# A change to a kernel

A Trainium2 kernel in raw Bass. Each change is traced through the code before it is run; then its result is given, and at the end why.

## The inputs

From the reference program:

~~~python
kernel_name = 'mk_seq_preln_d1_jaxref_r8_05b1f2'
~~~

The reference program's inputs, by name, type and shape:

~~~text
L0_attn_x: float32 [2, 2048, 256]
L0_attn_wq: float32 [256, 256]
L0_attn_wk: float32 [256, 256]
L0_attn_wv: float32 [256, 256]
L0_attn_wo: float32 [256, 256]
L0_attn_fq1_w: float32 [16, 16]
L0_attn_fq1_b: float32 [16]
L0_attn_fq2_w: float32 [16, 16]
L0_attn_fq2_b: float32 [16]
L0_attn_fk1_w: float32 [16, 16]
L0_attn_fk1_b: float32 [16]
L0_attn_fk2_w: float32 [16, 16]
L0_attn_fk2_b: float32 [16]
L0_attn_norm_w: float32 [16]
L0_ffn_w_router: float32 [256, 32]
L0_ffn_corr_bias: float32 [32]
L0_ffn_gate_w: float32 [32, 256, 176]
L0_ffn_up_w: float32 [32, 256, 176]
L0_ffn_down_w: float32 [32, 176, 256]
L0_ffn_sh_gate_w: float32 [256, 352]
L0_ffn_sh_up_w: float32 [256, 352]
L0_ffn_sh_down_w: float32 [352, 256]
~~~

## The kernel

This version passes the check below. Parts that the changes do not touch are left out, as marked.

~~~python
from contextlib import ExitStack
import numpy as np
import concourse.bass as bass
from concourse import mybir
F32 = mybir.dt.float32
BF16 = mybir.dt.bfloat16
I32 = mybir.dt.int32
U32 = mybir.dt.uint32
ALU = mybir.AluOpType
ACT = mybir.ActivationFunctionType
AX_X = mybir.AxisListType.X
P = 128
B, L, D = 2, 2048, 256
T = B * L
H, DK = 16, 16
KD = D // P
PAIRS = H // 2
SPAN = 256
ST = SPAN // P
QK_ORDER = (2, 3, 0, 1)
NSPAN = L // SPAN
E, M, TOPK, G, TOPK_G = 32, 176, 6, 8, 4
# ... lines 23 to 27 left out
REGION = T + P
ROW = D + 1
NROWS = E * REGION + P
NTILES = (T * TOPK + E * (P - 1)) // P
UNROLL = 8
SLOTS = 4
NT = -(-NTILES // UNROLL) * UNROLL
# ... lines 35 to 39 left out
FREE = 1
# ... lines 41 to 43 left out
ROUTE_NAMES = ("next_row", "cbias", "rows_d", "scattered", "passed",
# ... lines 45 to 49 left out
def moe_block_kernel(nc, x, wq, wk, wv, wo, fq1_w, fq1_b, fq2_w, fq2_b, fk1_w, fk1_b, fk2_w, fk2_b,
                     norm_w, w_router, corr_bias, gate_w, up_w, down_w, sh_gate_w, sh_up_w,
                     sh_down_w, out):
    rows_d = nc.dram_tensor("rows_d", [NROWS, ROW], F32)
    x2nT_d = nc.dram_tensor("x2nT_d", [P, KD, T], F32)
    acc_d = [nc.dram_tensor(f"acc{n}_d", [T + P, D], F32) for n in range(2)]
    with ExitStack() as ctx:
        def sb(name, shape, dt=F32, stack=ctx):
            return stack.enter_context(nc.sbuf_tensor(name, shape, dt))
        def sem(name):
            return ctx.enter_context(nc.semaphore(name))
        def sems(name, n=2):
            return [sem(f"{name}{k}") for k in range(n)]
        ident = sb("ident", [P, P])
# ... lines 64 to 67 left out
        shd = sb("shd", [P, 3, D])
        next_row = sb("next_row", [P, E])
        first_row = sb("first_row", [P, E])
        zeros = sb("zeros", [P, D])
# ... lines 72 to 74 left out
        scattered = sems("scattered")
        gu_loaded = sem("gu_loaded")
        sh_loaded = sem("sh_loaded")
        xs_loaded = sems("xs_loaded")
        router_cols = sem("router_cols")
        passed = sem("passed")
# ... lines 81 to 105 left out
        xp = [sb(f"xp{b}", [P, ST, ROW]) for b in range(B)]
        score_made = sem("score_made")
        route_step = sem("route_step")
        chosen_made = sem("chosen_made")
        rank_ready = sem("rank_ready")
        slots_made = sem("slots_made")
        rank_read = sem("rank_read")
        dispatched = sems("dispatched")
        id_made = sems("id_made")
        zeroed = sem("zeroed")
        have = locals()
        route = {name: have[name] for name in ROUTE_NAMES}
        phase_a(nc, ctx, sb, sem, sems, locals())
        phase_b(nc, ctx, sb, sem, sems, locals())
# ... lines 120 to 124 left out
def apart(eng, sem, value, passed):
    eng.wait_ge(sem, value)
    eng.sem_inc(passed, 1)
def routing(nc, dve, R, pr, j):
    k0 = 0
    def step(ins):
# ... lines 131 to 133 left out
        apart(dve, R["route_step"], ROUTE_LINKS * j + (SETUP_LINKS + k0), R["passed"])
    def group_scores():
        dve.wait_ge(R["score_made"], FREE + j + 1)
# ... lines 137 to 157 left out
    def pick_experts():
# ... lines 159 to 161 left out
        step(nc.vector.tensor_copy(R["epick"][:, :, 0:TOPK], R["etop"][:, :, 0:TOPK]))
# ... lines 163 to 166 left out
    def find_rows():
# ... lines 168 to 174 left out
        for b in range(B):
            dve.wait_ge(R["dispatched"][b], FREE + j)
# ... lines 177 to 180 left out
        dve.wait_ge(R["rank_read"], FREE + j + 1)
# ... lines 182 to 188 left out
        for before in range(n):
            nc.tensor.matmul(dst, R["onesb"][:], R["chosen"][:, before, :], start=False, stop=(before == n - 1))
    for n in range(NB):
        ins = nc.tensor.matmul(pr[:, NB * E:(NB + 1) * E], R["onesb"][:], R["chosen"][:, n, :],
                               start=(n == 0), stop=(n == NB - 1))
    ins.then_inc(R["rank_ready"], 1)
def dispatch(pool, R, j):
    apart(pool, R["slots_made"], j + 1, R["passed"])
    for b in range(B):
        apart(pool, R["id_made"][b], j + 1, R["passed"])
        for t in range(ST):
            for k in range(TOPK):
                pool.indirect_dma_start(
                    R["rows_d"][:, :],
                    bass.IndirectOffsetOnAxis(ap=R["slots"][:, b * ST + t, k:k + 1], axis=0),
                    R["xp"][b][:, t, :], None).then_inc(R["scattered"][b], 16)
    for b in range(B):
        apart(pool, R["scattered"][b], 16 * ST * TOPK * (j + 1), R["dispatched"][b])
def phase_a(nc, ctx, sb, sem, sems, g):
    x, acc_d, x2nT_d = g["x"], g["acc_d"], g["x2nT_d"]
    ident, wgu, wr, next_row, first_row, zeros = (
        g[k] for k in ("ident", "wgu", "wr", "next_row", "first_row", "zeros"))
    gu_loaded, sh_loaded, router_cols, passed = (
        g[k] for k in ("gu_loaded", "sh_loaded", "router_cols", "passed"))
    R, zeroed = g["route"], g["zeroed"]
    tri, onesb, ids, xp, id_made, score, score_made, rank_read, dispatched = (
        R[k] for k in ("tri", "onesb", "ids", "xp", "id_made", "score", "score_made", "rank_read", "dispatched"))
    with ExitStack() as own:
        def t2(name, shape, dt=F32):
            return [sb(f"{name}{b}", shape, dt, own) for b in range(2)]
        def t1(name, shape, dt=F32):
            return sb(name, shape, dt, own)
        ones128 = t1("ones128", [P, P])
        hblock = t1("hblock", [P, 8, DK])
        kvmask = t1("kvmask", [P, P])
        hmean = t1("hmean", [P, P])
        cmask = t1("cmask", [P, P])
        head_on = t1("head_on", [P, 8])
        eps_col = t1("eps_col", [P, 1])
        first_i = t1("first_i", [P, E], I32)
        rep16 = t1("rep16", [DK, 8, DK])
        f4 = t1("f4", [DK, 69])
        rep = t1("rep", [P, 69])
        wqk = t1("wqk", [P, 4, KD, D])
        wvT = t1("wvT", [P, KD, D])
        woT = t1("woT", [P, KD, D])
        xt = t2("xt", [P, ST, D])
        xr = t2("xr", [P, ST, D])
# ... lines 237 to 242 left out
        spare = t1("spare", [P, 1])
        a1 = t1("a1", [P, 2, SPAN])
# ... lines 245 to 258 left out
        x2 = t2("x2", [P, ST, D])
# ... lines 260 to 268 left out
        attn_loaded = sem("attn_loaded")
        const_step = sem("const_step")
        consts_made = sem("consts_made")
        setup_pe = sem("setup_pe")
        setup_dve = sem("setup_dve")
        xr_loaded = sems("xr_loaded")
        x_loaded, x_stats, x_aggr, x_std, xn_made = (
            sems(n) for n in ("x_loaded", "x_stats", "x_aggr", "x_std", "xn_made"))
        x_rstd, x2_rstd = (sem(n) for n in ("x_rstd", "x2_rstd"))
        sq_made, ms_ready, ostd_made, orstd_made = (sem(n) for n in ("sq_made", "ms_ready", "ostd_made", "orstd_made"))
        xt_turned, xnT_made, proj_ready, a1_made, q_made = (
            sems(n) for n in ("xt_turned", "xnT_made", "proj_ready", "a1_made", "q_made"))
        qz_made = sems("qz_made")
        v_ready, vz_made, kt_ready, ktok_made = (
            sems(n) for n in ("v_ready", "vz_made", "kt_ready", "ktok_made"))
        s_ready = sem("s_ready")
        s_masked = sem("s_masked")
        kv_ready, kvm_made, o_ready, oT_made = (sems(n) for n in ("kv_ready", "kvm_made", "o_ready", "oT_made"))
        y_ready, x2_made, x2_stored, x2_stats, x2_aggr, x2_std, xp_made = (
            sems(n) for n in ("y_ready", "x2_made", "x2_stored", "x2_stats", "x2_aggr", "x2_std",
                              "xp_made"))
        x2t_turned, x2nT_made, x2nT_stored = (
            sems(n) for n in ("x2t_turned", "x2nT_made", "x2nT_stored"))
        logit_ready = sem("logit_ready")
        block = own.enter_context(nc.Block())
        def span(ap, b, i):
            return ap[bass.ds(b * L + i * SPAN, SPAN), :].rearrange("(t p) d -> p t d", p=P)
# ... lines 296 to 298 left out
        def _(sp):
            for n, w in enumerate((g["wq"], g["wk"], g["wv"], g["wo"])):
                sp.dma_start(nat[:, n, :, :], w.rearrange("(r p) d -> p r d", p=P)).then_inc(attn_loaded, 16)
            for n, w in enumerate((g["fq1_w"], g["fq2_w"], g["fk1_w"], g["fk2_w"])):
                sp.dma_start(f4[:, n * DK:(n + 1) * DK], w).then_inc(attn_loaded, 16)
            for n, v in enumerate((g["fq1_b"], g["fq2_b"], g["fk1_b"], g["fk2_b"], g["norm_w"])):
                sp.dma_start(f4[:, 64 + n:65 + n], v.unsqueeze(1)).then_inc(attn_loaded, 16)
            sp.dma_start(R["cbias"][:], g["corr_bias"].partition_broadcast(P)).then_inc(attn_loaded, 16)
            sp.dma_start(wr[:], g["w_router"].rearrange("(k p) e -> p k e", p=P)).then_inc(attn_loaded, 16)
            def load_experts(i):
                for k in range(KD):
                    for w, at in ((g["gate_w"], 0), (g["up_w"], M + 1)):
                        sp.dma_start(wgu[:, bass.ds(i * (E // NSPAN), E // NSPAN), k, at:at + M],
                                      w[bass.ds(i * (E // NSPAN), E // NSPAN), k * P:(k + 1) * P, :].rearrange(
                                          "e p m -> p e m")).then_inc(gu_loaded, 16)
            def next_input(j):
                for b in range(B):
                    sp.wait_ge(xt_turned[b], FREE + j)
                    sp.dma_start(xt[b][:], span(x_rows, b, j)).then_inc(x_loaded[b], 16)
            def one_span(i, last):
                load_experts(i)
                for b in range(B):
                    sp.wait_ge(x2_made[b], FREE + i)
                    sp.dma_start(xr[b][:], span(x_rows, b, i)).then_inc(xr_loaded[b], 16)
                if not last:
                    next_input(i + 1)
                for b in range(B):
                    sp.wait_ge(x2_made[b], FREE + i + 1)
                    sp.dma_start(span(acc_d[1], b, i), x2[b][:]).then_inc(x2_stored[b], 16)
                for b in range(B):
                    apart(sp, x2nT_made[b], FREE + i + 1, passed)
                    sp.dma_start(x2nT_d[:, :, bass.ds(b * L + i * SPAN, SPAN)], x2nT[b][:])\
                      .then_inc(x2nT_stored[b], 16)
            next_input(0)
            sp.wait_ge(consts_made, 1)
            for n in range(2):
                sp.dma_start(acc_d[n][T:T + P, :], zeros[:]).then_inc(zeroed, 16)
            with sp.Fori(0, NSPAN - 1) as i:
                one_span(i, False)
            for b in range(B):
                sp.wait_ge(x2nT_stored[b], FREE + 16 * (NSPAN - 1))
            sp.dma_start(g["xs0"][:], x2nT_d[:, :, 0:SP_TOK]).then_inc(g["xs_loaded"][0], 16)
            one_span(NSPAN - 1, True)
            sp.wait_ge(gu_loaded, 16 * 4 * NSPAN)
            sp.wait_ge(zeroed, 32)
            for b in range(B):
                sp.wait_ge(x2_stored[b], FREE + 16 * NSPAN)
                sp.wait_ge(x2nT_stored[b], FREE + 16 * NSPAN)
        @block.gpsimd
        def _(pool):
            for free in (*xt_turned, *x2_made, *x2nT_stored, *x2_stored, *dispatched, *x2nT_made, score_made, rank_read, *oT_made):
                pool.sem_inc(free, FREE)
# ... lines 351 to 359 left out
            link(pool.memset(ident[:], 0.0))
            keep(ident[:], [[-1, P]], 0, 1, ALU.not_equal, 1.0)
# ... lines 362 to 387 left out
            with pool.Fori(1, NSPAN) as i:
                spread_q(i)
                dispatch(pool, R, i - 1)
            for b in range(B):
                pool.wait_ge(R["scattered"][b], 16 * ST * TOPK * (NSPAN - 1))
        @block.scalar
        def _(act):
# ... lines 395 to 407 left out
            def input_turned(j):
                for b in range(B):
                    act.wait_ge(xt_turned[b], FREE + j + 1)
# ... lines 411 to 430 left out
            def squares(i, u):
                b, t = u % 2, u // 2
                act.wait_ge(o_ready[b], ST * i + t + 1)
                if t == 0:
                    act.wait_ge(x2nT_stored[b], FREE + 16 * i)
# ... lines 436 to 443 left out
            def one_span(i, last):
# ... lines 445 to 481 left out
                for b in range(B):
                    act.wait_ge(x2t_turned[b], i + 1)
                    act.wait_ge(oT_made[b], FREE + i + 1)
# ... lines 485 to 489 left out
                nc.scalar.activation(spare[:], eps_col[:], ACT.Sqrt).then_inc(passed, 1)
# ... lines 491 to 495 left out
            with act.Fori(0, NSPAN - 1) as i:
                one_span(i, False)
            one_span(NSPAN - 1, True)
        @block.vector
        def _(dve):
# ... lines 501 to 507 left out
            link(nc.vector.tensor_copy(rep16[:], bc(ident[0:DK, 0:DK], 1, 8)))
# ... lines 509 to 527 left out
            def layer_stats(src, ready, st, m, stats, aggr, b, i):
# ... lines 529 to 531 left out
                for t in range(ST):
                    apart(dve, stats[b], ST * i + t + 1, passed)
# ... lines 534 to 572 left out
            def one_span(i, first, last):
                parts = [lambda: None] * 4 if first else routing(nc, dve, R, pr, i - 1)
# ... lines 575 to 605 left out
                for b in range(B):
                    dve.wait_ge(y_ready[b], i + 1)
                    dve.wait_ge(xr_loaded[b], 16 * i + 16)
                    dve.wait_ge(x2_stored[b], FREE + 16 * i)
                    nc.vector.tensor_tensor(x2[b][:], pg[:, 2 + b, :].rearrange("p (t d) -> p t d", t=ST), xr[b][:],
                                            ALU.add).then_inc(x2_made[b], 1)
                    dve.wait_ge(x2_made[b], FREE + i + 1)
                    layer_stats(x2, lambda t: None, bst2, mv2, x2_stats, x2_aggr, b, i)
                for b in range(B):
# ... lines 615 to 617 left out
                    dve.wait_ge(dispatched[b], FREE + i)
                    for t in range(ST):
                        nc.vector.tensor_scalar(xp[b][:, t, 0:D], x2[b][:, t, :], mv2[b][:, t, 0:1],
                                                rstd2[b][:, t:t + 1], ALU.subtract, ALU.mult).then_inc(xp_made[b], 1)
                    nc.vector.tensor_copy(xp[b][:, :, D:ROW].bitcast(I32),
                                          ids[:, bass.ds((L // P) * b + ST * i, ST)].unsqueeze(2)).then_inc(id_made[b], 1)
# ... lines 624 to 633 left out
            with dve.Fori(1, NSPAN - 1) as i:
                one_span(i, False, False)
            one_span(NSPAN - 1, False, True)
# ... lines 637 to 639 left out
        def _(pe):
# ... lines 641 to 645 left out
            for n, bank in ((2, 2), (3, 3)):
                for k in range(KD):
                    for r in range(KD):
                        ins = nc.tensor.transpose(pg[:, bank, (k * KD + r) * P:(k * KD + r + 1) * P],
                                                  nat[:, n, r, k * P:(k + 1) * P], ident[:])
            pe.wait_ge(setup_dve, 2)
            for m in range(4):
                ins = nc.tensor.transpose(pg[:, 1, m * P:(m + 1) * P], gsb[:, m, :], ident[:])
# ... lines 654 to 662 left out
            for b in range(B):
                nc.tensor.matmul(pkv[:, b, 0:2 * P], ident[:], zeros[:, 0:2 * P], start=True, stop=True)
            pe.wait_ge(setup_dve, 4)
            def turn(src, b, bank):
                for k in range(KD):
                    for t in range(ST):
                        ins = nc.tensor.transpose(pg[:, bank, k * SPAN + t * P:k * SPAN + (t + 1) * P],
                                                  src[b][:, t, k * P:(k + 1) * P], ident[:])
# ... lines 671 to 692 left out
            def scores(i, u):
                b, t = u % 2, u // 2
                pe.wait_ge(qz_made[b], (16 * i + 8 * t + 8, 10 * i + 8 * t + 2)[b])
                for f in range(2):
# ... lines 697 to 701 left out
                    for half in range(2):
                        ins = nc.tensor.matmul(pg[:, 2 * f + half, :], kT[b][:, f, t * P:(t + 1) * P],
                                               qz[u % 2][:, f, 4 * half:4 * half + 4, :].rearrange("p h m -> p (h m)"),
                                               start=True, stop=True)
                    ins.then_inc(s_ready, 1)
            def outputs(i, u):
                b, t = u % 2, u // 2
                if t == 0:
                    pe.wait_ge(oT_made[b], FREE + i)
# ... lines 711 to 726 left out
            def mean_squares(i, u):
# ... lines 728 to 731 left out
                else:
                    pe.wait_ge(rank_read, FREE + i)
# ... lines 734 to 744 left out
            def one_span(i, first, last):
                for b in range(B):
                    pe.wait_ge(x2nT_made[b], FREE + i)
# ... lines 748 to 750 left out
                for b in range(B):
                    pe.wait_ge(q_made[1], 4 * i + b + 1)
                    for t in range(ST):
                        for k in range(KD):
                            ins = nc.tensor.matmul(pg[:, b, t * D:(t + 1) * D], xnT[b][:, k, t * P:(t + 1) * P],
                                                   wvT[:, k, :], start=(k == 0), stop=(k == KD - 1))
                    ins.then_inc(v_ready[b], 1)
                for b in range(B):
                    pe.wait_ge(q_made[1], 4 * i + b + 3)
                    for t in range(ST):
                        for f in range(2):
                            ins = nc.tensor.transpose(pg[:, 2 + b, (2 * t + f) * P:(2 * t + f + 1) * P],
                                                      kT[b][:, f, t * P:(t + 1) * P], ident[:])
                    ins.then_inc(kt_ready[b], 1)
                scores(i, 0)
                if not first:
                    rank(nc, pe, R, pr, i - 1)
                for u in range(UNITS):
                    if u + 1 < UNITS:
                        scores(i, u + 1)
                    outputs(i, u)
                    add_state(i, u)
                    if u:
                        mean_squares(i, u - 1)
                if not last:
                    turn_input(i + 1)
                mean_squares(i, UNITS - 1)
                if not last:
                    project_ahead(i + 1)
                for b in range(B):
                    pe.wait_ge(oT_made[b], FREE + i + 1)
                    if not last:
                        pe.wait_ge(xnT_made[b], i + 2)
                    for t in range(ST):
                        for f in range(2):
                            ins = nc.tensor.matmul(pg[:, 2 + b, t * D:(t + 1) * D], oT[b][:, f, t * P:(t + 1) * P],
                                                   woT[:, f, :], start=(f == 0), stop=(f == 1))
                    ins.then_inc(y_ready[b], 1)
                if not last:
                    project_second(i + 1, range(2))
                for b in range(B):
                    pe.wait_ge(xp_made[b], ST * i + ST)
                    turn(xp, b, 2 + b).then_inc(x2t_turned[b], 1)
                for b in range(B):
                    pe.wait_ge(x2nT_made[b], FREE + i + 1)
                    for t in range(ST):
                        for k in range(KD):
                            n = b * ST + t
                            ins = nc.tensor.matmul(pr[:, 2 * P + n * E:2 * P + (n + 1) * E],
                                                   x2nT[b][:, k, t * P:(t + 1) * P],
                                                   wr[:, k, :], start=(k == 0), stop=(k == KD - 1))
                ins.then_inc(logit_ready, 1)
            turn_input(0)
            project_ahead(0)
            project_second(0, range(2))
            one_span(0, True, False)
            with pe.Fori(1, NSPAN - 1) as i:
                one_span(i, False, False)
            one_span(NSPAN - 1, False, True)
def phase_b(nc, ctx, sb, sem, sems, g):
    rows_d, x2nT_d, acc_d = (g[k] for k in ("rows_d", "x2nT_d", "acc_d"))
    ident, wgu, shg, shu, shd, next_row, first_row, zeros, part_f = (
        g[k] for k in ("ident", "wgu", "shg", "shu", "shd", "next_row", "first_row", "zeros", "part_f"))
    with ExitStack() as own:
        def t1(name, shape, dt=F32):
            return sb(name, shape, dt, own)
        wd = t1("wd", [P, E, 2, D])
        pad_row = t1("pad_row", [P, ROW])
        pad_slots = t1("pad_slots", [P, E + 1], U32)
        pad_f = t1("pad_f", [P, E + 1])
        jj_i = t1("jj_i", [P, 2], I32)
        jj = t1("jj", [P, 2])
        cnt = t1("cnt", [P, E])
        cnt_i = t1("cnt_i", [P, E], I32)
        tiles_of = t1("tiles_of", [P, E])
        tile_end = t1("tile_end", [P, E])
        onesE = t1("onesE", [P, E])
        before = t1("before", [P, 2, E])
        started = t1("started", [P, 2, E])
        expert = t1("expert", [P, 2])
        tile_at = t1("tile_at", [P, 2])
# ... lines 832 to 842 stand in the diff
        hs_both = [t3(f"hs{n}", [P, SP_TOK]) for n in range(1, 3)]
# ... lines 844 to 849 stand in the diff
        table_step = sem("table_step")
        table_made = sem("table_made")
        table_turned = sem("table_turned")
        table_ready = sem("table_ready")
        xs_loaded, sh_stored = g["xs_loaded"], sems("sh_stored")
        gate_ready, sig_made, sgu_made, hs_made, sh_y_ready, ys_made = (
            sems(n) for n in ("gate_ready", "sig_made", "sgu_made", "hs_made", "sh_y_ready", "ys_made"))
        FT = [(0, P), (P, P), (2 * P, MS - 2 * P)]
        NSH = T // SP_TOK
        STEPS = NSH // 2
        R = g["route"]
        def before_it(i, s):
            return (i, 0) if s else (i - 1, 1)
        block = shared.enter_context(nc.Block())
        @block.sync
        def _(sp):
            def load(i, s):
                at = (2 * i + s) * SP_TOK
                sp.dma_start(xs[s][:], x2nT_d[:, :, bass.ds(at, SP_TOK)]).then_inc(xs_loaded[s], 16)
# ... lines 869 to 882 stand in the diff
            def one_body(i, first):
                for s in range(2):
                    for n, (f0, fn) in enumerate(FT):
                        u = (3 * s + n) // 2
                        q = (3 * s + n) % 2
                        act.wait_ge(gate_ready[q], 3 * i + u + 1)
                        nc.scalar.activation(sig[q][0:fn, :], pb[0:fn, 2 * q, :], ACT.Sigmoid).then_inc(sig_made[q], 1)
                        if first and s == 0 and n < 2:
                            act.wait_ge(xs_loaded[n], 16)
                            act.dma_start(wd[0:MH, :, n, :], g["down_w"][:, n * MH:(n + 1) * MH, :].rearrange(
                                "e p d -> p e d")).then_inc(down_loaded, 16)
            one_body(0, True)
            with act.Fori(1, STEPS) as i:
                one_body(i, False)
            act.wait_ge(down_loaded, 32)
        @block.gpsimd
        def _(pool):
            for free in (*sh_stored, *hs_made, *sh_y_ready, *ys_made):
                pool.sem_inc(free, FREE)
            n = 0
            def link(ins):
                nonlocal n
                n += 1
                ins.then_inc(pool_step, 1)
                pool.wait_ge(pool_step, n)
            link(pool.memset(pad_row[:], 0.0))
            link(pool.iota(pad_row[:, D:ROW].bitcast(I32), pattern=[[0, 1]], base=T, channel_multiplier=1))
            link(pool.iota(jj_i[:], pattern=[[P, 2]], base=0, channel_multiplier=1))
            link(pool.memset(onesE[:], 1.0))
            dispatch(pool, R, NSPAN - 1)
            pool.wait_ge(pad_made, 1)
            for e in range(E + 1):
                pool.indirect_dma_start(rows_d[:, :], bass.IndirectOffsetOnAxis(ap=pad_slots[:, e:e + 1], axis=0),
                                        pad_row[:], None).then_inc(padded, 16)
            pool.wait_ge(padded, 16 * (E + 1))
            for b in range(B):
                pool.wait_ge(R["scattered"][b], 16 * ST * TOPK * NSPAN)
        @block.vector
        def _(dve):
            n = 0
            def link(ins):
                nonlocal n
                n += 1
                ins.then_inc(table_step, 1)
                dve.wait_ge(table_step, n)
            def make_table():
                link(nc.vector.tensor_scalar(pad_f[:, 0:E], next_row[:], part_f[:, 0:1], -1.0, ALU.add, ALU.add))
                link(nc.vector.tensor_scalar(pad_f[:, E:E + 1], part_f[:], float(E * REGION), None, ALU.add))
                nc.vector.tensor_copy(pad_slots[:], pad_f[:]).then_inc(pad_made, 1)
                dve.wait_ge(pool_step, 4)
                link(nc.vector.tensor_tensor(cnt[:], next_row[:], first_row[:], ALU.subtract))
                link(nc.vector.tensor_scalar(cnt_i[:], cnt[:], float(P - 1), None, ALU.add))
                link(nc.vector.tensor_scalar(cnt_i[:], cnt_i[:], 7, None, ALU.logical_shift_right))
                link(nc.vector.tensor_copy(tiles_of[:], cnt_i[:]))
                link(nc.vector.tensor_tensor_scan(tile_end[:], onesE[:], tiles_of[:], 0.0, ALU.mult, ALU.add))
                link(nc.vector.tensor_copy(jj[:], jj_i[:]))
                link(nc.vector.tensor_tensor(before[:], bc(tile_end[:], 1, 2), bc(jj[:], 2, E), ALU.is_le))
                link(nc.vector.tensor_reduce(expert[:], before[:], AX_X, ALU.add))
                link(nc.vector.tensor_tensor(started[:], before[:], bc(tiles_of[:], 1, 2), ALU.mult))
                link(nc.vector.tensor_reduce(tile_at[:], started[:], AX_X, ALU.add))
                link(nc.vector.tensor_tensor(tile_at[:], jj[:], tile_at[:], ALU.subtract))
                link(nc.vector.tensor_scalar(inside[:], expert[:], float(E) - 0.5, float(P), ALU.is_lt, ALU.mult))
                link(nc.vector.tensor_tensor(tile_at[:], tile_at[:], inside[:], ALU.mult))
                link(nc.vector.scalar_tensor_tensor(out=table[:, 0:2], in0=expert[:], scalar=float(REGION), in1=tile_at[:],
                                                    op0=ALU.mult, op1=ALU.add))
                link(nc.vector.tensor_scalar(table[:, 2:4], expert[:], float(E - 1), None, ALU.min))
                nc.vector.memset(cnt[:, 0:1], 0.0).then_inc(table_made, 1)
            def read_table():
                dve.wait_ge(table_turned, 1)
                nc.vector.tensor_copy(table_i[:].rearrange("p n t -> p (n t)"), pb[0:1, 7, :]).then_inc(table_ready, 1)
            def hidden(i, s, n):
                f0, fn = FT[n]
                u = (3 * s + n) // 2
                q = (3 * s + n) % 2
                dve.wait_ge(sig_made[q], 3 * i + u + 1)
                nc.vector.tensor_tensor(sgu[q][0:fn, :], pb[0:fn, 2 * q, :], sig[q][0:fn, :], ALU.mult)\
                  .then_inc(sgu_made[q], 1)
                dve.wait_ge(sgu_made[q], 3 * i + u + 1)
                if n == 0:
                    dve.wait_ge(sh_y_ready[s], FREE + i)
                else:
                    dve.wait_ge(sh_y_ready[1 - s], FREE + i + s)
                nc.vector.tensor_tensor(hs[s][n][0:fn, :], pb[0:fn, 2 * q + 1, :], sgu[q][0:fn, :], ALU.mult)\
# ... lines 966 to 974 stand in the diff
            group_scores()
            hidden(0, 0, 1)
            pick_groups()
            hidden(0, 0, 2)
            pick_experts()
            hidden(0, 1, 0)
            find_rows()
            take_output(0, 0)
# ... lines 983 to 995 stand in the diff
            def gate_up(i, s, n):
                f0, fn = FT[n]
                u = (3 * s + n) // 2
                q = (3 * s + n) % 2
                pe.wait_ge(hs_made[q], FREE + 3 * i + u)
                for w, bank in ((shg, 2 * q), (shu, 2 * q + 1)):
                    for k in range(KD):
                        ins = nc.tensor.matmul(pb[0:fn, bank, :], w[:, k, f0:f0 + fn], xs[s][:, k, :],
                                               start=(k == 0), stop=(k == KD - 1))
                ins.then_inc(gate_ready[q], 1)
            def down(i, s):
                for q in range(2):
                    pe.wait_ge(hs_made[q], FREE + 3 * i + (3 * s + 3 + 1 - q) // 2)
                if s == 0:
                    pe.wait_ge(ys_made[1], FREE + 2 * i)
                else:
                    pe.wait_ge(ys_made[0], FREE + 2 * i + 2)
                for t in range(4):
                    for n, (f0, fn) in enumerate(FT):
                        ins = nc.tensor.matmul(pb[:, 4 + t // 2, (t % 2) * D:(t % 2 + 1) * D],
                                               hs[s][n][0:fn, t * P:(t + 1) * P], shd[0:fn, n, :],
                                               start=(n == 0), stop=(n == 2))
                ins.then_inc(sh_y_ready[s], 1)
            pe.wait_ge(g["sh_loaded"], 64)
            pe.wait_ge(xs_loaded[0], 16)
            for n in range(3):
                gate_up(0, 0, n)
            pe.wait_ge(xs_loaded[1], 16)
            gate_up(0, 1, 0)
            rank(nc, pe, R, pb[:, 6, :], NSPAN - 1)
# ... lines 1026 to 1031 stand in the diff
                    gate_up(i, s, 0)
# ... lines 1033 to 1053 stand in the diff
        h = ring("h", 2, [P, M])
        hT = ring("hT", 2, [MH, 2, P])
        ye = ring("ye", SLOTS, [P, D])
        token = [sb(f"token{s}", [P, 1], U32, own) for s in range(SLOTS)]
# ... lines 1058 to 1064 stand in the diff
                              "hT_made", "ye_ready", "ye_made"))
        sums_loaded, so_made, so_stored = (sems(n, SUMS) for n in ("sums_loaded", "so_made", "so_stored"))
        ROUNDS = NT // UNROLL
        flat = table_i[:].rearrange("o n t -> o (n t)")
        def use(r, s):
            return (UNROLL // 2) * r + s // 2
        def held(r, s):
            return (UNROLL // SLOTS) * r + s // SLOTS
        def off(r, s, n):
            return r + (s + n) // UNROLL, (s + n) % UNROLL
        with nc.Block() as block:
# ... lines 1076 to 1086 stand in the diff
                    one_round(r, False)
                for z in range(SLOTS):
                    sp.wait_ge(added[z], 16 * (NT // SLOTS))
                with sp.Fori(0, T // SP_TOK // SUMS) as i:
                    for s in range(SUMS):
                        sp.wait_ge(so_stored[s], FREE + 16 * i)
                        for n, dst in enumerate((s0, s1)):
                            sp.dma_start(dst[s], acc_d[n][bass.ds((SUMS * i + s) * SP_TOK, SP_TOK), :].rearrange(
                                "(t p) d -> p t d", p=P)).then_inc(sums_loaded[s], 16)
            @block.gpsimd
            def _(pool):
                for free in so_stored:
                    pool.sem_inc(free, FREE)
                for s in range(2):
                    pool.wait_ge(sh_stored[s], all_stored)
                def one_round(r, first):
                    for s in range(UNROLL):
                        z = s % SLOTS
                        if not (first and s < 2):
                            apart(pool, added[(s - 2) % SLOTS], 16 * held(*off(r, s, -2)) + 16, passed)
                        apart(pool, ye_made[s % 2], use(r, s) + 1, passed)
                        pool.indirect_dma_start(
                            acc_d[s % 2][:, :],
                            bass.IndirectOffsetOnAxis(ap=token[z][:], axis=0),
                            ye[z][:], None, compute_op=ALU.add).then_inc(added[z], 16)
                one_round(0, True)
                with pool.Fori(1, ROUNDS) as r:
                    one_round(r, False)
            @block.scalar
            def _(act):
                def turned_in(r, s):
                    p = s % 2
                    act.wait_ge(x_turned[p], use(r, s) + 1)
                    nc.scalar.activation(xeT[p][:].rearrange("p k t -> p (k t)"), pb[:, p, 0:2 * P], ACT.Copy)\
                      .then_inc(xeT_made[p], 1)
                def hidden_turned(r, s):
                    p = s % 2
                    act.wait_ge(h_turned[p], use(r, s) + 1)
                    nc.scalar.activation(hT[p][:].rearrange("p k t -> p (k t)"), pb[0:MH, 4 + p, 0:2 * P], ACT.Copy)\
                      .then_inc(hT_made[p], 1)
                def one_round(r, first, last):
                    for s in range(UNROLL):
                        p = s % 2
                        act.wait_ge(gu_ready[p], use(r, s) + 1)
                        nc.scalar.activation(sg[p][:], pb[:, 2 + p, 0:M + 1], ACT.Sigmoid).then_inc(sg_made[p], 1)
                        if not (last and s == UNROLL - 1):
                            turned_in(*off(r, s, 1))
                        if not (first and s == 0):
                            hidden_turned(*off(r, s, -1))
                turned_in(0, 0)
                one_round(0, True, False)
                with act.Fori(1, ROUNDS - 1) as r:
                    one_round(r, False, False)
                one_round(ROUNDS - 1, False, True)
                hidden_turned(ROUNDS - 1, UNROLL - 1)
                with act.Fori(0, T // SP_TOK // SUMS) as i:
                    for s in range(SUMS):
                        act.wait_ge(so_made[s], i + 1)
                        act.dma_start(out[bass.ds((SUMS * i + s) * SP_TOK, SP_TOK), :].rearrange(
                            "(t p) d -> p t d", p=P), s0[s]).then_inc(so_stored[s], 16)
                for s in range(SUMS):
                    act.wait_ge(so_stored[s], FREE + 16 * (T // SP_TOK // SUMS))
            @block.vector
            def _(dve):
                def taken(r, s):
                    z = s % SLOTS
                    dve.wait_ge(ye_ready[s % 2], use(r, s) + 1)
                    dve.wait_ge(added[z], 16 * held(r, s))
                    nc.vector.tensor_copy(ye[z][:], pb[:, 6 + s % 2, 0:D]).then_inc(ye_made[s % 2], 1)
                def one_round(r, first):
                    for s in range(UNROLL):
                        p = s % 2
                        dve.wait_ge(sg_made[p], use(r, s) + 1)
                        z = s % SLOTS
                        dve.wait_ge(row_loaded[z], 16 * held(r, s) + 16)
                        dve.wait_ge(added[z], 16 * held(r, s))
                        nc.vector.tensor_copy(token[z][:], xe[z][:, D:ROW].bitcast(U32))
                        nc.vector.tensor_tensor(hg[p][:], pb[:, 2 + p, 0:M], sg[p][:, 0:M], ALU.mult)\
                          .then_inc(hg_made[p], 1)
                        dve.wait_ge(hg_made[p], use(r, s) + 1)
                        nc.vector.scalar_tensor_tensor(out=h[p][:], in0=hg[p][:], scalar=sg[p][:, M:M + 1],
                                                       in1=pb[:, 2 + p, M + 1:WIDE], op0=ALU.mult, op1=ALU.mult)\
                          .then_inc(h_made[p], 1)
                        if not (first and s < 2):
                            taken(*off(r, s, -2))
# ... lines 1172 to 1174 left out
                for s in range(UNROLL - 2, UNROLL):
# ... lines 1176 to 1181 left out
            def _(pe):
                def turn_rows(r, s):
                    p = s % 2
                    z = s % SLOTS
                    pe.wait_ge(row_loaded[z], 16 * held(r, s) + 16)
                    pe.wait_ge(xeT_made[p], use(r, s))
                    for k in range(KD):
                        ins = nc.tensor.transpose(pb[:, p, k * P:(k + 1) * P], xe[z][:, k * P:(k + 1) * P], ident[:])
                    ins.then_inc(x_turned[p], 1)
                def expert_of(r, s):
                    return pe.value_load(flat[0:1, bass.ds(2 * P + UNROLL * r + s, 1)], min_val=0, max_val=E - 1)
                def gate_up(r, s, e):
                    p = s % 2
                    pe.wait_ge(xeT_made[p], use(r, s) + 1)
                    pe.wait_ge(h_made[p], use(r, s))
                    for k in range(KD):
                        ins = nc.tensor.matmul(pb[:, 2 + p, 0:WIDE], xeT[p][:, k, :],
                                               wgu[:, bass.ds(e, 1), k, :].rearrange("p o c -> p (o c)"),
                                               start=(k == 0), stop=(k == KD - 1))
                    ins.then_inc(gu_ready[p], 1)
                def down(r, s, e):
                    p = s % 2
                    pe.wait_ge(hT_made[p], use(r, s) + 1)
                    pe.wait_ge(ye_made[p], use(r, s))
                    for k in range(2):
                        ins = nc.tensor.matmul(pb[:, 6 + p, 0:D], hT[p][:, k, :],
                                               wd[0:MH, bass.ds(e, 1), k, :].rearrange("p o d -> p (o d)"),
                                               start=(k == 0), stop=(k == 1))
                    ins.then_inc(ye_ready[p], 1)
                def turn_hidden(r, s):
                    p = s % 2
                    pe.wait_ge(h_made[p], use(r, s) + 1)
                    pe.wait_ge(hT_made[p], use(r, s))
                    for k in range(2):
                        ins = nc.tensor.transpose(pb[0:MH, 4 + p, k * P:(k + 1) * P],
                                                  h[p][:, k * MH:(k + 1) * MH], ident[:])
                    ins.then_inc(h_turned[p], 1)
                def one_round(r, first=False, last=False):
                    known = {}
                    for s in range(UNROLL + 2 * last):
                        if s < UNROLL:
# ... lines 1223 to 1225 left out
                        if not last or s < UNROLL - 1:
                            turn_rows(*off(r, s, 1))
                        if s <= UNROLL and not (first and s == 0):
                            turn_hidden(*off(r, s, -1))
                        done = off(r, s, -2)
                        if s < 2 and not first:
                            known[s - 2] = expert_of(*done)
                        if s + 1 < UNROLL:
# ... lines 1234 to 1237 left out
                one_round(0, first=True)
# ... lines 1239 to 1245 left out
def kernel(**inputs):
# ... lines 1247 to 1254 left out
    out = nc.dram_tensor("out_0", (B, L, D), F32, kind="ExternalOutput").ap()
# ... lines 1256 to 1258 left out
~~~

## The check

Each version is built for the chip and then run in the instruction-level simulator with its race detector on. The run must end, and the outputs must be finite and agree with the reference within bounds. A version can fail by a data race, a semaphore race, a deadlock, NaN or inf, wrong values, a read of memory that it has not written, or a refusal by the build. The simulator fills memory that was never written with NaN and refuses most reads of bytes that still belong to an earlier tile.

## Change 1, to the kernel above

~~~diff
--- before.py
+++ after.py
@@ -832,11 +832,12 @@
         inside = t1("inside", [P, 2])
         table = t1("table", [P, 4])
         table_i = t1("table_i", [1, 4, P], I32)
+        xe = [t1(f"xe{s}", [P, ROW]) for s in range(SLOTS)]
+        ys = t1("ys", [P, 4, D])
         shared = ExitStack()
         def t3(name, shape):
             return sb(name, shape, F32, shared)
         xs = [g["xs0"], t3("xs1", [P, KD, SP_TOK])]
-        ys = [t3(f"ys{s}", [P, 4, D]) for s in range(2)]
         sig = [t3(f"sig{s}", [P, SP_TOK]) for s in range(2)]
         sgu = sig
         hs_own = [t3(f"hs0_{s}", [P, SP_TOK]) for s in range(2)]
@@ -844,6 +845,7 @@
         hs = [[hs_own[s], *hs_both] for s in range(2)]
         pb = own.enter_context(nc.psum_tensor("pb", [P, 8, 512], F32))
         down_loaded = sem("down_loaded")
+        row_loaded = sems("row_loaded", SLOTS)
         pool_step = sem("pool_step")
         pad_made = sem("pad_made")
         padded = sem("padded")
@@ -869,14 +871,21 @@
             def store(i, s):
                 sp.wait_ge(ys_made[s], FREE + 2 * i + 2)
                 sp.dma_start(acc_d[0][bass.ds((2 * i + s) * SP_TOK, SP_TOK), :].rearrange("(t p) d -> p t d", p=P),
-                             ys[s][:]).then_inc(sh_stored[s], 16)
+                             ys[:]).then_inc(sh_stored[s], 16)
             load(0, 1)
             with sp.Fori(0, STEPS - 1) as i:
                 for s in range(2):
                     store(i, s)
                     load(i + 1, s)
-            for s in range(2):
-                store(STEPS - 1, s)
+            store(STEPS - 1, 0)
+            sp.wait_ge(table_ready, 1)
+            for b in range(B):
+                sp.wait_ge(R["scattered"][b], 16 * ST * TOPK * NSPAN)
+            sp.wait_ge(padded, 16 * (E + 1))
+            for s in range(SLOTS):
+                row = sp.value_load(table_i[0:1, 0, s:s + 1], min_val=0, max_val=NROWS - P)
+                sp.dma_start(xe[s][:], rows_d[bass.ds(row, P), :]).then_inc(row_loaded[s], 16)
+            store(STEPS - 1, 1)
         @block.scalar
         def _(act):
             act.wait_ge(g["sh_loaded"], 64)
@@ -966,9 +975,9 @@
                   .then_inc(hs_made[q], 1)
             def take_output(i, s):
                 dve.wait_ge(sh_y_ready[s], FREE + i + 1)
-                dve.wait_ge(sh_stored[s], FREE + 16 * i)
+                dve.wait_ge(sh_stored[1 - s], FREE + 16 * (i + s))
                 for half in range(2):
-                    nc.vector.tensor_copy(ys[s][:, 2 * half:2 * half + 2, :],
+                    nc.vector.tensor_copy(ys[:, 2 * half:2 * half + 2, :],
                                           pb[:, 4 + half, :].rearrange("p (t d) -> p t d", t=2)).then_inc(ys_made[s], 1)
             group_scores, pick_groups, pick_experts, find_rows = routing(nc, dve, R, pb[:, 6, :], NSPAN - 1)
             hidden(0, 0, 0)
@@ -983,13 +992,13 @@
             hidden(0, 1, 1)
             make_table()
             hidden(0, 1, 2)
+            read_table()
             with dve.Fori(1, STEPS) as i:
                 for s in range(2):
                     hidden(i, s, 0)
                     take_output(*before_it(i, s))
                     for n in range(1, 3):
                         hidden(i, s, n)
-            read_table()
             take_output(STEPS - 1, 1)
         @block.tensor
         def _(pe):
@@ -1026,6 +1035,10 @@
             down(0, 0)
             gate_up(0, 1, 1)
             gate_up(0, 1, 2)
+            pe.wait_ge(table_made, 1)
+            for n in range(4):
+                ins = nc.tensor.transpose(pb[0:1, 7, n * P:(n + 1) * P], table[:, n:n + 1], ident[:])
+            ins.then_inc(table_turned, 1)
             with pe.Fori(1, STEPS) as i:
                 for s in range(2):
                     pe.wait_ge(xs_loaded[s], 16 * i + 16)
@@ -1033,21 +1046,16 @@
                     down(*before_it(i, s))
                     gate_up(i, s, 1)
                     gate_up(i, s, 2)
-            pe.wait_ge(table_made, 1)
-            for n in range(4):
-                ins = nc.tensor.transpose(pb[0:1, 7, n * P:(n + 1) * P], table[:, n:n + 1], ident[:])
-            ins.then_inc(table_turned, 1)
             down(STEPS - 1, 1)
         shared.close()
-        phase_c(nc, sb, sem, sems, g, wd, table_i, table_ready, pb, sh_stored, FREE + 16 * STEPS)
-def phase_c(nc, sb, sem, sems, g, wd, table_i, table_ready, pb, sh_stored, all_stored):
+        phase_c(nc, sb, sem, sems, g, wd, table_i, xe, row_loaded, pb, sh_stored, FREE + 16 * STEPS)
+def phase_c(nc, sb, sem, sems, g, wd, table_i, xe, row_loaded, pb, sh_stored, all_stored):
     rows_d, acc_d, ident, wgu = (g[k] for k in ("rows_d", "acc_d", "ident", "wgu"))
     passed = g["passed"]
     out = g["out"].rearrange("b l d -> (b l) d")
     with ExitStack() as own:
         def ring(name, n, shape):
             return [sb(f"{name}{s}", shape, F32, own) for s in range(n)]
-        xe = ring("xe", SLOTS, [P, ROW])
         xeT = ring("xeT", 2, [P, KD, P])
         sg = ring("sg", 2, [P, M + 1])
         hg = ring("hg", 2, [P, M])
@@ -1058,7 +1066,6 @@
         room = wgu[:].rearrange("p e k c -> p (e k c)")[:, 0:2 * SUMS * 4 * D].rearrange(
             "p (n s t d) -> p n s t d", n=2, s=SUMS, t=4)
         s0, s1 = ([room[:, n, s, :, :] for s in range(SUMS)] for n in range(2))
-        row_loaded = sems("row_loaded", SLOTS)
         added = sems("added", SLOTS)
         x_turned, xeT_made, gu_ready, sg_made, hg_made, h_made, h_turned, hT_made, ye_ready, ye_made = (
             sems(n) for n in ("e_x_turned", "xeT_made", "gu_ready", "sg_made", "hg_made", "h_made", "h_turned",
@@ -1076,11 +1083,10 @@
             @block.sync
             def _(sp):
                 def one_round(r, first):
-                    for s in range(UNROLL):
+                    for s in range(SLOTS if first else 0, UNROLL):
                         row = sp.value_load(flat[0:1, bass.ds(UNROLL * r + s, 1)], min_val=0, max_val=NROWS - P)
                         z = s % SLOTS
-                        if not (first and s < SLOTS):
-                            apart(sp, h_made[s % 2], use(*off(r, s, -SLOTS)) + 1, passed)
+                        apart(sp, h_made[s % 2], use(*off(r, s, -SLOTS)) + 1, passed)
                         sp.dma_start(xe[z][:], rows_d[bass.ds(row, P), :]).then_inc(row_loaded[z], 16)
                 one_round(0, True)
                 with sp.Fori(1, ROUNDS) as r:
~~~

### Trace

1. The hunks, in order.
- xe (four [P, ROW]) and one ys [P,4,D] are allocated from phase B's `own`; the two ys in `shared` go.
- `row_loaded` is made in phase B.
- SP: stores read the single ys; before the last store come waits on table_ready, scattered and padded, then four loads into xe.
- take_output waits on `sh_stored[1 - s]` for `FREE + 16 * (i + s)`.
- DVE: read_table moves ahead of the loop.
- PE: the table transposes into bank 7 move ahead of the loop.
- Phase C: xe and row_loaded become parameters and table_ready is dropped; round 0 on SP starts at s = 4.

2. Space. Per partition, xe is 4*257*4 = 4112 B and ys is 4096 B, so `own` grows by 8208 B, alignment left out. `shared` shrinks by 8192 B. By these raw sizes, alignment left out, phase B grows by 16 B. Phase C already held xe, so it grows by the 4096 B of ys, while `shared` (xs1 4096, sig 4096, hs0 4096, hs1/hs2 4096) is closed by then. Its rings are about 12 KB against those 16 KB. The absolute total depends on left-out allocations, but the peak barely moves.

3. Is a store of ys complete before ys is overwritten? T = 4096. If SP_TOK is 512, as the 512-column bank and `t` up to 4 imply, NSH = 8 and STEPS = 4. The outputs go in the order (0,0), (0,1), (1,0), and so on.
- (0,0): sh_stored[1] >= 1, met by Pool's FREE. There is no earlier user.
- (0,1): sh_stored[0] >= 1+16, store (0,0) landed.
- (1,0): sh_stored[1] >= 17, store (0,1) landed.
- (2,1): sh_stored[0] >= 1+48, store (2,0) landed.
- (3,1): sh_stored[0] >= 65, store (3,0) landed.
Each wait names the immediately preceding store at its full count. The Trainium skill's DMA page says that only the full 16 means all data has landed. Could two DMAs in flight share one of these semaphores? Store (i,1) is issued after ys_made[1] for (i,1), whose DVE predecessor (i,0) had already waited for store (i-1,1). Likewise, store (i,0) follows the wait of (i-1,1) on store (i-1,0). No two overlap.

4. Can one ys make SP, DVE and PE wait in a circle? SP runs store(i,0), load(i+1,0), store(i,1), load(i+1,1). DVE's take_output(i,1), inside trip i+1 at s = 0, needs store(i,0). That store needs only take_output(i,0), done in trip i at s = 1 (or before the loop for i = 0). PE's gate_up(i+1,0,0) needs load(i+1,0), which stands right behind store(i,0). Down(i,1) follows it and waits for ys_made[0] >= FREE+2i+2, already met by take_output(i,0). Load(i+1,1) needs take_output(i,1), and PE's gate_up(i+1,1,0) comes after down(i,1). The chain moves forward only.

5. xs reuse: load(i+1,s) follows `ys_made[s], FREE + 2 * i + 2`. That implies down(i,s) finished, and PE issued gate_up(i,s,*) before it; matmuls complete in order. The load is still safe.

6. The moved transposes. PE has issued gate_up(0,1,2) when it waits for table_made. Can DVE reach the end of make_table?
- Before make_table comes hidden(0,1,1), which needs gate_up(0,1,1): q = 0, u = 2, waiting for hs_made[0] >= FREE+2, met by (0,0,0) and (0,0,2).
- gate_up(0,1,2) has q = 1 and u = 2, and needs hs_made[1] >= FREE+2, met by (0,0,1) and (0,1,0).
- make_table waits for `pool_step, 4`, and Pool's four linked instructions precede its dispatch.
- rank was issued earlier on PE, and down(0,0) too, for take_output(0,0).
DVE then does hidden(0,1,2), whose matmuls are already issued ahead of PE's wait, and read_table waits for table_turned. No cycle.

7. Does bank 7 have another user? gate_up writes banks 2q and 2q+1, so 0 to 3. down writes 4 and 5, and routing uses 6. In phase B's block, bank 7 belongs to the table alone. DVE reads it after table_turned, which sits on the last transpose. The table operands were written by linked instructions before table_made. The transposes fill 4*128 = 512 columns, one bank, and the copy reads them all.

8. SP's early reads. Who writes table_i? Read_table does, incrementing table_ready on the copy itself, and SP waits for 1. The index `[0:1, 0, s:s+1]` for s = 0..3 equals flat 0..3, the same entries as `UNROLL * r + s` at r = 0. It is a [1,1] int32 operand as before.

9. Is rows_d finished when SP loads 128 rows? Scattered[b] receives 2*6 DMAs per span, 16 each, so 192 per span and 1536 after eight; SP waits for 16*2*6*8 = 1536. Pads are 33 DMAs, 528, and SP waits for `16 * (E + 1)` = 528. Both are grand totals, so no partial set can meet them, and each semaphore has only Pool's increments. Pads go out after dispatch has waited for the scatters, so their order is kept. Could these waits starve anyone? Pool needs slots_made, id_made and pad_made from DVE ahead of its loop, nothing from SP's tail.

10. Lifetime across the block's end. Store (3,1) may still be reading ys, and xe loads may be in flight, when `shared` closes. Both buffers live in `own`, so phase C's rings cannot take their bytes. Pool in phase C still waits for sh_stored[s] >= FREE+64 before adding to acc_d, the DRAM that the store writes.

11. Phase C counts. SP skips s = 0..3; row_loaded[z] gets 16 from the early load. Slot 0 at s = 4 waits for h_made[0] >= use(0,0)+1 = 1 and brings row_loaded[0] to 32. Its consumer at s = 4 has held = 1 and wants 32. At s = 7, h_made[1] >= use(0,3)+1 = 2. At r = 1, s = 0, off gives round 0, s = 4, so h_made[0] >= 3. PE's transpose and DVE's token copy of a slot precede its h_made through the gu/sg chain and DVE's queue. First consumers want row_loaded[z] >= 16, met by the early load.

12. Dropping table_ready from phase C: its SP part, printed whole in the kernel, did not wait on it, and the block boundary follows read_table. PE's remaining part is partly left out, so a leftover use cannot be excluded, but nothing printed names it.

13. Weighing. The riskiest new access is SP's read of rows_d into xe before the block ends; the full-count waits on scattered (1536) and padded (528), with table_ready, close it. The single ys is closed by the alternating sh_stored wait. Small doubts remain about the unseen space total and left-out lines. The forecast is that the version passes.

Verdict before the run: it passes the check (chance of passing: 88 in 100).

### Result

The version passed the check.

## Why change 1 passed

A near version failed with a data race:

~~~text
RaceCondition: Single-core race (core 0)
WRITE(hg0) without proper synchronization with prior op READ(ys) that updates sh_stored1 to 65, but this WRITE only waited on sh_stored1 >= 49. The prior op is SDMA packets on HWDGE queue of SP (qSPDynamicHW) engines 0,1,2,3,4,5,6,7,8,9,10,11,12,13,14,15 (#132 on engine 0).
Prior Instruction I-2294 :  SP DMACopy wait:S[ys_made1]>=9 out=[dt.float32@acc0_d_set+917504:[[256, 128], [32768, 4], [1, 256]]] in=[dt.float32@ys_set:[[1024, 128], [256, 4], [1, 256]]] queue=qSPDynamicHW mode=Copy oob_is_err=True cce_op=AluOpType.bypass single_packet=False ant_dge_precooked=True  update:S[sh_stored1]+=16
[cut]
~~~

From that version to this one:

~~~diff
--- before.py
+++ after.py
@@ -834,9 +834,9 @@
         table_i = t1("table_i", [1, 4, P], I32)
         xe = [t1(f"xe{s}", [P, ROW]) for s in range(SLOTS)]
+        ys = t1("ys", [P, 4, D])
         shared = ExitStack()
         def t3(name, shape):
             return sb(name, shape, F32, shared)
         xs = [g["xs0"], t3("xs1", [P, KD, SP_TOK])]
-        ys = t3("ys", [P, 4, D])
         sig = [t3(f"sig{s}", [P, SP_TOK]) for s in range(2)]
         sgu = sig
~~~

The easiest place to break is the end of phase B. `store(STEPS - 1, 1)` is the last DMA there, and no DVE line waits for it. `take_output(3, 0)` waits for `sh_stored[1]` at 1+16*3 = 49, and `take_output(3, 1)` for `sh_stored[0]` at 1+16*4 = 65. Only Pool waits for 65 on `sh_stored[1]`, before it adds into `acc_d`. DVE can therefore enter phase C while the DMA still reads `ys`.

What keeps this harmless is `ys = t1("ys", [P, 4, D])`. It takes the bytes from phase B's `own`, which outlives `shared.close()`, so no phase C ring can receive them.

The near version had `ys = t3("ys", [P, 4, D])`, in `shared`. Its message names WRITE(hg0) against READ(ys), a store that waited for `ys_made1` >= 9 = FREE+2*3+2. The store writes at offset 917504 = 7*512*256, so it is (3,1). It brings `sh_stored1` to 65, while the write had waited only for 49. That `hg0` received the freed bytes follows from the pair in the message. The rule is in the code and the message: a compute instruction that writes a freed buffer must be ordered after the completion of the DMA that reads the old bytes. The Trainium skill's DMA page adds that only the full 16 means completion.

On a chip. No chip run of this version is shown, and a pass in the simulator leaves that open.

The trace in hindsight. The forecast was right. Step 10 decided it: store (3,1) may still read `ys` when `shared` closes, and `own` keeps the bytes out of the rings. The near version's run confirms that hazard. Step 3 had already derived the waits behind its 49, and its assumption that SP_TOK is 512 fits the message's offset 917504. Step 13 called the read of `rows_d` the riskiest access; no run shown tests that read without its waits (not run). Step 2 left the space total open and step 12 rested on left-out PE lines about `table_ready`; the pass settles both for the build and the simulator.

To carry over. When a change merges two buffers or moves other DMAs ahead of the last DMA that reads one, check whether the buffer's bytes are handed to the next phase, and whether every engine that writes there first is ordered after that DMA's completion.
